# A change to a kernel

A Trainium2 kernel in Tile for eight cores. Each change is traced through the code before it is run; then its result is given, and at the end why.

## The inputs

From the reference program:

~~~python
kernel_name = 'mk_adaln_d1_jaxref_r4_969ac7'
_drawn_inputs = setup_float32
def setup_float32(seed: int=0):
    np.random.seed(seed)
    _w = jnp.asarray
    def _L0_attn_setup():
        import jax, jax.numpy as jnp
        import numpy as np
        HIDDEN = 512
        NUM_HEADS = 16
        HEAD_DIM = HIDDEN // NUM_HEADS
        RANK = 64
        BATCH = 1
        SEQ = 512
        key = jax.random.key(0)
        k1, k2, k3, k4, k5 = jax.random.split(key, 5)
        s_in = 0.02
        return {'hidden_states': jax.random.normal(k1, (BATCH, SEQ, HIDDEN), jnp.float32), 'Wq': jax.random.normal(k2, (RANK, HIDDEN), jnp.float32) * s_in, 'Wk': jax.random.normal(k3, (RANK, HIDDEN), jnp.float32) * s_in, 'Wv': jax.random.normal(k4, (HIDDEN, HIDDEN), jnp.float32) * s_in, 'Wo': jax.random.normal(k5, (HIDDEN, HIDDEN), jnp.float32) * s_in}
    _L0_attn_in = _L0_attn_setup()
    def _L0_ffn_setup():
        import math
        import jax, jax.numpy as jnp
        import numpy as np
        DIM = 512
        RANK = 8
        B, T = (4, 1024)
        def _orthogonal(key, n):
            a = jax.random.normal(key, (n, n), dtype=jnp.float32)
            q, r = jnp.linalg.qr(a)
            q = q * jnp.sign(jnp.diagonal(r))[None, :]
            return q
        key = jax.random.key(0)
        kx, kf = jax.random.split(key)
        x = jax.random.normal(kx, (B, T, DIM), dtype=jnp.float32)
        fkeys = jax.random.split(kf, RANK)
        factors = jnp.stack([_orthogonal(fkeys[r], DIM) * (r + 1) ** (-0.5) for r in range(RANK)])
        bias = jnp.zeros((DIM,), dtype=jnp.float32)
        return {'x': x, 'factors': factors, 'bias': bias}
    _L0_ffn_in = _L0_ffn_setup()
    _L0_c = _w((lambda *s: np.random.randn(*s).astype(np.float32) * 0.05)(4, 512))
    _L0_wmod = _w((lambda *s: np.random.randn(*s).astype(np.float32) * 0.05)(512, 6 * 512) * 512 ** (-0.5))
    _d = {'L0_attn_hidden_states': _L0_attn_in['hidden_states'], 'L0_attn_Wq': _L0_attn_in['Wq'], 'L0_attn_Wk': _L0_attn_in['Wk'], 'L0_attn_Wv': _L0_attn_in['Wv'], 'L0_attn_Wo': _L0_attn_in['Wo'], 'L0_ffn_factors': _L0_ffn_in['factors'], 'L0_ffn_bias': _L0_ffn_in['bias'], 'L0_c': _L0_c, 'L0_wmod': _L0_wmod}
    _x0 = _d['L0_attn_hidden_states']
    _d['L0_attn_hidden_states'] = jax.random.normal(jax.random.fold_in(jax.random.key(0), 1), (4, 1024, 512), dtype=_x0.dtype)
    del _x0
    return _d
def setup_float32(seed=0):
    import zlib
    import numpy as np
    out = dict(_drawn_inputs(seed))
    spreads = {'L0_ffn_bias': (0.0, 0.877)}
    factors = {'L0_attn_Wq': 7.96, 'L0_attn_Wk': 7.449, 'L0_attn_Wv': 7.243, 'L0_attn_Wo': 7.234}
    for name, (base, spread) in spreads.items():
        noise = np.random.default_rng([zlib.crc32(name.encode()), seed]).standard_normal(out[name].shape)
        drawn = base * np.exp(spread * noise) if base else spread * noise
        out[name] = jnp.asarray(drawn.astype(out[name].dtype))
    for name, factor in factors.items():
        out[name] = (out[name] * factor).astype(out[name].dtype)
    return out
def setup_inputs():
    return {k: jnp.asarray(v).astype(jnp.bfloat16) for k, v in setup_float32(0).items()}
~~~

## The kernel

This version passes the check below.

~~~python
from concourse import bass, mybir
from concourse.libnrt import (
    PhysicalAddress,
    get_dma_mask_from_physical,
    logical_to_physical_core_id,
)
from concourse.kernels.custom_comms.operand import DstId, remote_transfer
from concourse.masks import make_identity
F32 = mybir.dt.float32
BF16 = mybir.dt.bfloat16
F16 = mybir.dt.float16
ALU = mybir.AluOpType
ACTF = mybir.ActivationFunctionType
ET = mybir.EngineType
AX = mybir.AxisListType
P = 128
D = 512
EPS = 1e-5
MAX_SCALE = 64.0
def input_shard_spec():
    cores = ("core_a", "core_b", "hbm")
    return {
        "L0_attn_hidden_states": (("core_a", "core_b"), "hbm", None),
        "L0_attn_Wo": (("core_b", "hbm"), None),
        "L0_ffn_factors": (None, ("core_b", "hbm"), None),
        "L0_wmod": (None, cores),
    }
class Route:
    def __init__(self, arm):
        self.arm = arm
        self.rank = arm.logical % 8
        self.first = arm.logical - self.rank
    def phys(self, rank):
        return logical_to_physical_core_id(self.first + rank, self.arm.node_id_4)
    def mask(self, rank):
        return get_dma_mask_from_physical(self.arm.pa.phys, self.phys(rank))
    def mask_between(self, src, dst):
        return get_dma_mask_from_physical(self.phys(src), self.phys(dst))
    def dst(self, rank):
        pa = PhysicalAddress.from_phys(self.phys(rank))
        return DstId(rid=pa.rid, pnc=pa.pnc)
    def die_masks(self):
        first = self.rank - self.rank % 4
        taken, res = 0, {}
        for k in sorted(
            range(first, first + 4), key=lambda k: (bin(self.mask(k)).count("1"), k)
        ):
            free = self.mask(k) & ~taken
            mine = [e for e in range(16) if free >> e & 1][:4]
            assert len(mine) == 4
            res[k] = sum(1 << e for e in mine)
            taken |= res[k]
        return res
def split(mask, n):
    engines = [e for e in range(16) if mask >> e & 1]
    return [sum(1 << e for e in engines[k::n]) for k in range(n)]
def arms(tc, engines):
    for arm in tc.SwitchCoreId(engines, n=256):
        yield Route(arm)
def kernel(tc, ins, outs):
    nc = tc.nc
    with (
        tc.sbuf_pool(name="const", bufs=1) as cp,
        tc.sbuf_pool(name="work", bufs=2) as wp,
        tc.psum_pool(name="ps", bufs=1) as pp,
        tc.manual_schedule(
            engines={ET.PE, ET.Activation, ET.DVE, ET.Pool, ET.SP}
        ),
    ):
        build(tc, nc, ins, outs[0], cp, wp, pp)
def build(tc, nc, ins, out, cp, wp, pp):
    def ps(tag, shape, dt, name):
        return pp.tile(shape, dt, name=name, tag=tag)
    def sb(shape, dt, name):
        return cp.tile(shape, dt, name=name)
    c_sb = sb([4, D], BF16, "c_sb")
    x_sb = sb([P, 4, D], BF16, "x_sb")
    wm_sb = sb([P, 4, 384], BF16, "wm_sb")
    wqk_sb = sb([P, D], BF16, "wqk_sb")
    wo_sb = sb([P, D], BF16, "wo_sb")
    wv_sb = sb([P, 4, D], BF16, "wv_sb")
    f_sb = sb([P, 8, D], BF16, "f_sb")
    bias_sb = sb([P, D], BF16, "bias_sb")
    x_in = ins["L0_attn_hidden_states"]
    nc.scalar.dma_start(out=c_sb[:], in_=ins["L0_c"][:, :])
    nc.sync.dma_start(out=x_sb[:, 0, :], in_=x_in[0, 0:P, :])
    wm_in = ins["L0_wmod"][:, :].rearrange("(t p) c -> p t c", p=P)
    for t in (0, 2):
        nc.sync.dma_start(out=wm_sb[:, t : t + 2, :], in_=wm_in[:, t : t + 2, :])
    for t in range(1, 4):
        nc.sync.dma_start(out=x_sb[:, t, :], in_=x_in[0, t * P : (t + 1) * P, :])
    nc.sync.dma_start(out=wqk_sb[0:64, :], in_=ins["L0_attn_Wq"][:, :])
    nc.sync.dma_start(out=wqk_sb[64:128, :], in_=ins["L0_attn_Wk"][:, :])
    nc.sync.dma_start(out=wo_sb[:], in_=ins["L0_attn_Wo"][:, :])
    def load_wv(h):
        nc.sync.dma_start(
            out=wv_sb[:, :, h * 256 : (h + 1) * 256],
            in_=ins["L0_attn_Wv"][:, h * 256 : (h + 1) * 256].rearrange("(t p) d -> p t d", p=P),
        )
    load_wv(0)
    id_b = sb([P, P], BF16, "id_b")
    id_h = sb([P, P], F16, "id_h")
    ones_col = sb([P, 1], BF16, "ones_col")
    mhalf = sb([P, 4], F32, "mhalf")
    wake = sb([1, 1], F32, "wake")
    make_identity(nc, id_b[:])
    nc.vector.memset(wake[:], 0.0)
    nc.vector.memset(ones_col[:], 1.0)
    nc.vector.memset(mhalf[:], -0.5)
    nc.scalar.activation(wake[:], wake[:], ACTF.Exp)
    nc.vector.tensor_copy(id_h[:], id_b[:])
    zeros = sb([P, D], BF16, "zeros")
    nc.vector.memset(zeros[:], 0.0)
    def spin(n):
        idle_ps = ps("x", [P, D], F32, "idle_ps")
        for _ in range(n):
            nc.tensor.matmul(idle_ps[:], lhsT=id_b[:], rhs=zeros[:], start=True, stop=True)
    def load_factors(lo, hi):
        nc.vector.memset(f_sb[0:1, lo:hi, 0:1], 0.0)
        for g in range(lo, hi, 2):
            nc.sync.dma_start(
                out=f_sb[:, g : g + 2, :],
                in_=ins["L0_ffn_factors"][g : g + 2, :, :].rearrange("r d e -> d r e"),
            )
    mrow = sb([8, 384], F16, "mrow")
    wvo = sb([P, 4, 4, P], BF16, "wvo")
    fsum = sb([P, 4, D], BF16, "fsum")
    ka = [sb([65, D], F16, f"ka{h}") for h in range(2)]
    vp = [sb([P, 4, D], BF16, f"vp{h}") for h in range(2)]
    recv = sb([P, 8, 4, D], BF16, "recv")
    qa = sb([65, D], F16, "qa")
    kb = sb([P, D], F16, "kb")
    q2 = sb([P, D], F16, "q2")
    for h in range(2):
        nc.vector.memset(ka[h][64:65, :], MAX_SCALE)
    nc.vector.memset(recv[0:1, 1:8:3, :, 0:D:256], 0.0)
    nc.vector.memset(recv[0:1, 1:8:3, :, 1:D:256], 0.0)
    shared = [mrow, wvo, fsum, ka[1], kb, vp[1], recv]
    with tc.collective(
        replica_groups=[list(range(8))], shared_outs=[s[:] for s in shared], sems=25
    ) as cc:
        s_mod, s_f, s_k = cc.sems[0:3]
        s_wvo = cc.sems[3:5]
        s_v = cc.sems[5:8]
        s_o = cc.sems[8:24]
        s_l = cc.sems[24]
        spin(3)
        ct_ps = ps("r", [P, 4, 4], BF16, "ct_ps")
        for t in range(4):
            nc.tensor.transpose(
                ct_ps[:, t, :], c_sb[:, t * P : (t + 1) * P], id_b[0:4, 0:4]
            )
        ce = sb([P, 4, 4], F32, "ce")
        sct = sb([P, 4, 4, 2], BF16, "sct")
        nc.scalar.activation(ce[:], ct_ps[:], ACTF.Exp, scale=-1.0)
        st = sb([P, 4, 6], F32, "st")
        ag = sb([P, 4, 2], F32, "ag")
        rstd = sb([P, 4], F32, "rstd")
        ve = sb([P, 4], F32, "ve")
        xn = sb([P, 4, D], F16, "xn")
        ht = sb([P, 4, D], F16, "ht")
        tps = {}
        def stats(t):
            nc.vector.bn_stats(st[:, t, :], x_sb[:, t, :])
            nc.vector.bn_aggr(ag[:, t, :], st[:, t, :])
        def rsq(sl):
            nc.vector.tensor_scalar_add(ve[:, sl], ag[:, sl, 1], EPS)
            nc.gpsimd.tensor_tensor(
                out=rstd[:, sl], in0=ve[:, sl], in1=mhalf[:, sl], op=ALU.pow
            )
        def norm(t):
            nc.vector.tensor_scalar(
                out=xn[:, t, :], in0=x_sb[:, t, :], scalar1=ag[:, t, 0:1],
                scalar2=rstd[:, t : t + 1], op0=ALU.subtract, op1=ALU.mult,
            )
        def xpose(t):
            h = t // 2
            if t % 2 == 0:
                if h == 0:
                    tp = [ps(k, [P, 2, 2, P], F16, f"tp{k}") for k in "ox"]
                    where = (tp[0], 0), (tp[1], 0), (tp[0], 1), (tp[1], 1)
                else:
                    tp = [ps("s", [P, 4, 2, P], F16, "tps"), ps("y", [P, 1, 2, P], F16, "tpy")]
                    where = (tp[0], 0), (tp[1], 0), (tp[0], 1), (tp[0], 2)
                tps.update({(h, dt): tile[:, k, :, :] for dt, (tile, k) in enumerate(where)})
            for dt in range(4):
                nc.tensor.transpose(
                    tps[h, dt][:, t % 2, :], xn[:, t, dt * P : (dt + 1) * P], id_h[:]
                )
        nc.vector.bn_stats(st[:, 0, :], x_sb[:, 0, :])
        nc.vector.tensor_scalar_add(ce[:], ce[:], 1.0)
        nc.vector.reciprocal(ce[:], ce[:])
        nc.vector.bn_aggr(ag[:, 0, :], st[:, 0, :])
        rsq(slice(0, 1))
        nc.vector.tensor_tensor(
            out=sct[:], in0=ct_ps[:].unsqueeze(3).to_broadcast([P, 4, 4, 2]),
            in1=ce[:].unsqueeze(3).to_broadcast([P, 4, 4, 2]), op=ALU.mult,
        )
        spin(2)
        m_ps = ps("y", [8, 384], F32, "m_ps")
        for t in range(4):
            nc.tensor.matmul(
                m_ps[:], lhsT=sct[:, t, :, :].rearrange("p b k -> p (b k)"),
                rhs=wm_sb[:, t, :], start=t == 0, stop=t == 3,
            )
        spin(2)
        nc.vector.bn_stats(st[:, 1, :], x_sb[:, 1, :])
        nc.vector.bn_stats(st[:, 2, :], x_sb[:, 2, :])
        nc.vector.bn_aggr(ag[:, 1, :], st[:, 1, :])
        nc.vector.memset(wv_sb[0:1, 0:1, 256:257], 0.0)
        load_wv(1)
        nc.vector.bn_aggr(ag[:, 2, :], st[:, 2, :])
        mv = sb([8, 384], F16, "mv")
        nc.scalar.copy(mv[:], m_ps[:])
        inc = cc.remote_dma_broadcast_einops(
            mrow[:], mv[:], remote_sem=s_mod, rearrange="R S c -> S R c"
        )
        cc.wait_inc(s_mod, inc, acquire=[mrow[:]])
        rsq(slice(1, 3))
        load_factors(0, 4)
        nc.vector.bn_stats(st[:, 3, :], x_sb[:, 3, :])
        norm(0)
        nc.vector.bn_aggr(ag[:, 3, :], st[:, 3, :])
        rsq(slice(3, 4))
        wot = sb([P, 4, P], BF16, "wot")
        wot_ps = ps("s", [P, 4, P], BF16, "wot_ps")
        for ft in range(4):
            nc.tensor.transpose(wot_ps[:, ft, :], wo_sb[:, ft * P : (ft + 1) * P], id_b[:])
        nc.scalar.copy(wot[:], wot_ps[:])
        wqkt = sb([P, 4, P], BF16, "wqkt")
        wq_ps = ps("y", [P, 4, P], BF16, "wq_ps")
        for t in range(4):
            nc.tensor.transpose(wq_ps[:, t, :], wqk_sb[:, t * P : (t + 1) * P], id_b[:])
        nbias = sb([P, 1], F32, "nbias")
        nc.vector.scalar_tensor_tensor(
            out=nbias[:], in0=ag[:, 2, 0:1], scalar=-1.0, in1=rstd[:, 2:3], op0=ALU.mult,
            op1=ALU.mult,
        )
        nc.scalar.activation(
            xn[:, 2, :], x_sb[:, 2, :], ACTF.Identity, bias=nbias[:], scale=rstd[:, 2:3]
        )
        nc.scalar.copy(wqkt[:], wq_ps[:])
        norm(1)
        def send(pairs, local=None):
            for rt in arms(tc, [ET.Pool]):
                for to, src, dsts, sem in pairs:
                    if to == "die":
                        masks = rt.die_masks().items()
                    else:
                        peer = rt.rank ^ 1
                        masks = [(peer, m) for m in split(rt.mask(peer), len(dsts))]
                        assert sum(bin(m).count("1") for _, m in masks) == 16
                    cc.remote_dma_fused(
                        [
                            remote_transfer(
                                dst_ids=[rt.dst(k)], dma_engine_mask=m, remote_sem=sem.sem,
                                src=src, dst=dsts[n % len(dsts)](rt),
                            )
                            for n, (k, m) in enumerate(masks)
                        ],
                        local_sem=local,
                    )
        wvo_my = sb([P, 4, P], BF16, "wvo_my")
        def fuse(h, tag):
            w_ps = ps(tag, [P, 2, P], F32, f"wvo_ps{h}")
            for k in range(2):
                dt = h * 2 + k
                for ft in range(4):
                    nc.tensor.matmul(
                        w_ps[:, k, :], lhsT=wv_sb[:, ft, dt * P : (dt + 1) * P],
                        rhs=wot[:, ft, :], start=ft == 0, stop=ft == 3,
                    )
            return w_ps
        def send_fused(h, w_ps):
            dts = slice(h * 2, h * 2 + 2)
            nc.scalar.copy(wvo_my[:, dts, :], w_ps[:])
            send([("die", wvo_my[:, dts, :], [lambda rt: wvo[:, rt.rank % 4, dts, :]], s_wvo[h])], s_l)
            cc.wait_inc(s_wvo[h], 16, acquire=[wvo[:, :, dts, :]])
        mc_ps = ps("r", [P, 8, 3], F32, "mc_ps")
        mc = mc_ps[:].rearrange("p a b -> p (a b)")
        def columns():
            for b in range(3):
                nc.tensor.matmul(
                    mc_ps[:, :, b], lhsT=mrow[:, b * P : (b + 1) * P], rhs=id_h[0:8, 0:8],
                    start=True, stop=True,
                )
        gs = sb([8, 384], BF16, "gs")
        ga = sb([8, 384], BF16, "ga")
        mcol = sb([P, 4, 4], F32, "mcol")
        xpose(0)
        send_fused(0, fuse(0, "t"))
        columns()
        xpose(1)
        nc.vector.tensor_scalar(
            out=gs[:], in0=mrow[:], scalar1=0.0, scalar2=-0.5, op0=ALU.is_ge, op1=ALU.add
        )
        nc.gpsimd.tensor_tensor(out=ga[:], in0=mrow[:], in1=gs[:], op=ALU.mult)
        norm(3)
        nc.vector.tensor_scalar_add(mcol[:, 0, :], mc[:, 4:8], 1.0)
        nc.vector.tensor_copy(mcol[:, 1, :], mc[:, 0:4])
        load_factors(4, 6)
        xpose(2)
        xpose(3)
        w_ps1 = fuse(1, "t")
        def mod(dt, h):
            nc.vector.tensor_scalar(
                out=ht[:, dt, h * 256 : (h + 1) * 256], in0=tps[h, dt],
                scalar1=mcol[:, 0, dt : dt + 1], scalar2=mcol[:, 1, dt : dt + 1],
                op0=ALU.mult, op1=ALU.add,
            )
        def mod_act(dt, h):
            nc.scalar.activation(
                ht[:, dt, h * 256 : (h + 1) * 256], tps[h, dt],
                ACTF.Identity, bias=mcol[:, 1, dt : dt + 1], scale=mcol[:, 0, dt : dt + 1],
            )
        qk_ps = [ps(tag, [P, 256], F32, f"qk_ps{tag}") for tag in ("o", "x")]
        v_t = {}
        def project(t, dts=range(4)):
            if t not in v_t:
                v_t[t] = ps("tyor"[t], [P, 4, P], F32, f"v_ps{t}")
            for dt in dts:
                nc.tensor.matmul(
                    v_t[t][:], lhsT=ht[:, dt, t * P : (t + 1) * P], rhs=wvo[:, :, dt, :],
                    start=dt == 0, stop=dt == 3,
                )
        asked = [0, 0]
        def queries(h, dts):
            for dt in dts:
                asked[h] += 1
                nc.tensor.matmul(
                    qk_ps[h][:], lhsT=wqkt[:, dt, :], rhs=ht[:, dt, h * 256 : (h + 1) * 256],
                    start=asked[h] == 1, stop=asked[h] == 4,
                )
        f_my = sb([P, D], BF16, "f_my")
        f4 = sb([P, 4, D], F16, "f4")
        f2 = sb([P, 2, D], F16, "f2")
        def add(out_ap, a, b, eng=nc.vector):
            eng.tensor_tensor(out=out_ap, in0=a, in1=b, op=ALU.add)
        g_bc = [sb([P, D], BF16, f"g_bc{k}") for k in range(2)]
        def gate_row(k, ch, part, eng=nc.sync):
            first = ch * D // 384
            cut = 384 * (first + 1) - ch * D
            if part == 0:
                dst, src, n = slice(0, cut), ga[first : first + 1, 384 - cut :], cut
            else:
                dst, src, n = slice(cut, D), ga[first + 1 : first + 2, 0 : D - cut], D - cut
            eng.dma_start(out=g_bc[k][:, dst], in_=src.unsqueeze(1).to_broadcast([1, P, n]))
        mod(0, 0)
        mod_act(1, 0)
        mod(2, 0)
        mod_act(3, 0)
        mod_act(1, 1)
        send_fused(1, w_ps1)
        mod(0, 1)
        mod(2, 1)
        mod(3, 1)
        nc.vector.tensor_scalar(
            out=ga[:], in0=ga[:], scalar1=0.125, scalar2=4.0, op0=ALU.max, op1=ALU.mult
        )
        nc.vector.tensor_scalar(
            out=mcol[:, 2, :], in0=mc[:, 16:20], scalar1=1.0, scalar2=8.0 ** -0.5,
            op0=ALU.add, op1=ALU.mult,
        )
        nc.vector.tensor_tensor(out=ga[:], in0=ga[:], in1=gs[:], op=ALU.mult)
        nc.vector.tensor_scalar(
            out=mcol[:, 3, :], in0=mc[:, 12:16], scalar1=0.0, scalar2=8.0 ** -0.5,
            op0=ALU.add, op1=ALU.mult,
        )
        load_factors(6, 8)
        gate_row(0, 2, 0)
        gate_row(0, 2, 1)
        queries(0, (0, 2, 1, 3))
        queries(1, (0, 2))
        queries(1, (3, 1))
        project(0, (0,))
        def evac(eng, dst, lo, h, to=0):
            o, a = dst[to : to + 64, h * 256 : (h + 1) * 256], qk_ps[h][lo : lo + 64, :]
            if eng is nc.scalar:
                eng.copy(o, a)
            else:
                eng.tensor_copy(o, a)
        add(f4[:, 0:2, :], f_sb[:, 0:2, :], f_sb[:, 2:4, :])
        evac(nc.scalar, ka[0], 64, 0)
        evac(nc.scalar, ka[0], 64, 1)
        evac(nc.scalar, qa, 0, 0)
        evac(nc.scalar, q2, 0, 0, 64)
        project(1, (0,))
        project(0, (1,))
        project(1, (1,))
        send(
            [
                (
                    "peer", ka[0][0:64, :],
                    [lambda rt: ka[1][0:64, :], lambda rt: kb[64:128, :]], s_k,
                ),
            ]
        )
        cc.wait_inc(s_k, 16, acquire=[ka[1][0:64, :], kb[64:128, :]])
        gate_row(1, 5, 0)
        gate_row(1, 5, 1)
        nc.vector.memset(bias_sb[0:1, 0:1], 0.0)
        nc.sync.dma_start(
            out=bias_sb[:], in_=ins["L0_ffn_bias"][:].unsqueeze(0).to_broadcast([P, D])
        )
        evac(nc.scalar, qa, 0, 1)
        evac(nc.scalar, q2, 0, 1, 64)
        cbsb = sb([P, 4, P], F16, "cbsb")
        def cb_rows():
            nc.gpsimd.tensor_scalar(
                out=cbsb[:, :, 0:64], in0=mcol[:, 2, :].unsqueeze(2).to_broadcast([P, 4, 64]),
                scalar1=1.0 / D, scalar2=None, op0=ALU.mult,
            )
            nc.gpsimd.tensor_copy(
                cbsb[:, :, 64:128], mcol[:, 3, :].unsqueeze(2).to_broadcast([P, 4, 64])
            )
        add(f4[:, 2:4, :], f4[:, 0:2, :], f_sb[:, 4:6, :])
        add(f2[:, 0, :], f4[:, 2, :], f4[:, 3, :], nc.gpsimd)
        def values(t):
            if t not in v_t:
                project(t)
            nc.vector.tensor_tensor(
                out=vp[0][:, t, :], in0=v_t[t][:].rearrange("p a b -> p (a b)"), in1=g_bc[0][:],
                op=ALU.mult,
            )
        def send_values(lo, hi, sem):
            send([("peer", vp[0][:, lo:hi, :], [lambda rt: vp[1][:, lo:hi, :]], sem)], s_l)
            cc.wait_inc(sem, 16, acquire=[vp[1][:, lo:hi, :]])
        s_t = {}
        nms, pts, o_t, r_t, x2s, x2bs, rs2s, h2s = {}, {}, {}, {}, {}, {}, {}, {}
        def scores(i):
            s_ps = ps("sttt"[i], [P, 2, D], F32, f"s_ps{i}")
            for h, (q, k, rows) in enumerate(
                ((qa, ka[0], slice(0, 64)), (q2, kb, slice(64, 128)))
            ):
                nc.tensor.matmul(
                    s_ps[:, h, :], lhsT=q[rows, i * P : (i + 1) * P], rhs=k[rows, :],
                    start=True, stop=True,
                )
            s_t[i] = s_ps
        def row_max(i):
            nm = nms[i] = wp.tile([P, 1], BF16, name="nm")
            nc.vector.tensor_reduce(
                out=nm[:], in_=s_t[i][:], axis=AX.XY, op=ALU.max, negate=True
            )
        def shift(i):
            rows = ps("xoox"[i], [P, P], F32, f"shift_ps{i}")
            nc.tensor.matmul(
                rows[:], lhsT=nms[i][:].to_broadcast([P, P]), rhs=id_b[:], start=True, stop=True
            )
            nc.scalar.mul(qa[64:65, i * P : (i + 1) * P], rows[0:1, :], 1.0 / MAX_SCALE)
        t_t, rinvs = {}, {}
        def probs(i, jts=range(8), tag="s"):
            if i not in pts:
                pts[i] = wp.tile([P, 8, P], BF16, name="pt")
            t_ps = ps(tag, [P, len(jts), P], F32, f"t_ps{i}_{jts[0]}")
            t_t.update({(i, jt): (t_ps, k) for k, jt in enumerate(jts)})
            for k, jt in enumerate(jts):
                nc.tensor.matmul(
                    t_ps[:, k, :], lhsT=ka[jt // 4][:, (jt % 4) * P : (jt % 4 + 1) * P],
                    rhs=qa[:, i * P : (i + 1) * P], start=True, stop=True,
                )
        def exps(i, jts=range(8)):
            lo, hi = jts[0], jts[-1] + 1
            t_ps, k = t_t[i, lo]
            nc.scalar.activation(
                pts[i][:, lo:hi, :], t_ps[:, k : k + hi - lo, :], ACTF.Exp
            )
        sums = {}
        def row_sum(i):
            e = wp.tile([P, 2, D], BF16, name="e")
            sums[i] = wp.tile([P, 1], F32, name="rsum")[:]
            nc.scalar.activation(
                e[:], s_t[i][:], ACTF.Exp, bias=nms[i][:], accum_out=sums[i]
            )
        def row_sum_pe(i):
            r_ps = ps("yox"[i], [P, 1], F32, f"r_ps{i}")
            for jt in range(8):
                nc.tensor.matmul(
                    r_ps[:], lhsT=pts[i][:, jt, :], rhs=ones_col[:], start=jt == 0, stop=jt == 7
                )
            sums[i] = r_ps[:]
        def row_inv(i):
            rinvs[i] = wp.tile([P, 1], F32, name="rinv")
            nc.vector.reciprocal(rinvs[i][:], sums[i])
        def piece(cols):
            return {
                None: slice(0, D), 0: slice(0, 256), 1: slice(256, D), 2: slice(256, 384),
                3: slice(384, D),
            }[cols]
        def attend(i, jts, cols=None):
            if (i, cols) not in o_t:
                tag = "oy"[cols] if i == 2 else "r st"[cols] if i == 3 else "xr"[i]
                o_t[i, cols] = ps(tag, [P, D], F32, f"o_ps{i}_{cols}")
            sl = piece(cols)
            for jt in jts:
                nc.tensor.matmul(
                    o_t[i, cols][:, sl], lhsT=pts[i][:, jt, :], rhs=vp[jt // 4][:, jt % 4, sl],
                    start=jt == 0, stop=jt == 7,
                )
        def resid(i, cols=None):
            sl = piece(cols)
            if i not in x2s:
                x2s[i] = wp.tile([P, D], F16, name="x2", bufs=3)
            nc.vector.scalar_tensor_tensor(
                out=x2s[i][:, sl], in0=o_t[i, cols][:, sl], scalar=rinvs[i][:],
                in1=x_sb[:, i, sl], op0=ALU.mult, op1=ALU.add,
            )
        st2s, ag2s = {}, {}
        def half_stats(i, h):
            if i not in st2s:
                st2s[i] = wp.tile([P, i, 6], F32, name=f"st2_{i}")
            nc.vector.bn_stats(st2s[i][:, max(h - 1, 0) if i == 3 else h, :], x2s[i][:, piece(h)])
        def full_stats(i):
            st2s[i] = wp.tile([P, 1, 6], F32, name="st1")
            nc.vector.bn_stats(st2s[i][:, 0, :], x2s[i][:])
        def add_eps(i, eng=nc.vector):
            eng.tensor_scalar_add(st2s[i][:, 0, 2:3], st2s[i][:, 0, 2:3], D * EPS)
        moments = {}
        def moment(i, k):
            junk = wp.tile([P, D], F16, name="junk")
            moments[i, k] = wp.tile([P, 1], F32, name=f"moment{k}")
            nc.scalar.activation(
                junk[:], x2s[i][:], (ACTF.Identity, ACTF.Square)[k], accum_out=moments[i, k][:],
                scale=(1.0 / D, D ** -0.5)[k],
            )
        def mean_squared(i):
            m = moments[i, 0]
            moments[i, 2] = wp.tile([P, 1], F32, name="msq")
            nc.vector.scalar_tensor_tensor(
                out=moments[i, 2][:], in0=m[:], scalar=-1.0, in1=m[:], op0=ALU.mult,
                op1=ALU.mult,
            )
        def variance(i):
            ag2s[i] = wp.tile([P, 2], F32, name="ag2")
            nc.vector.tensor_scalar(
                out=ag2s[i][:, 1:2], in0=moments[i, 2][:], scalar1=moments[i, 1][:],
                scalar2=EPS, op0=ALU.add, op1=ALU.add,
            )
        def aggregate(i):
            ag2s[i] = wp.tile([P, 2], F32, name="ag2")
            nc.vector.bn_aggr(ag2s[i][:], st2s[i][:])
        def inv_std(i):
            rs2s[i] = wp.tile([P, 1], F32, name="rs2")
            nc.gpsimd.tensor_tensor(
                out=rs2s[i][:], in0=ag2s[i][:, 1:2], in1=mhalf[:, 0:1], op=ALU.pow
            )
        def rest(i, cols=slice(0, D), part=None):
            part = b1_bc if part is None else part
            src = x2bs if i in x2bs and i == 0 else x2s
            if i not in x2bs:
                x2bs[i] = wp.tile([P, D], F32, name="x2b", bufs=3)
            nc.gpsimd.tensor_tensor(
                out=x2bs[i][:, cols], in0=src[i][:, cols], in1=part[:, cols], op=ALU.add
            )
        t2s = {}
        def turn(i, dts=range(4), tag="x"):
            t2 = ps(tag, [P, 4, P], F16, f"t2_{i}_{dts[0]}")
            if i not in h2s:
                h2s[i] = wp.tile([P, 4, P], F16, name="h2")
            lo, hi = dts[0], dts[-1] + 1
            for dt in dts:
                nc.tensor.transpose(t2[:, dt, :], x2s[i][:, dt * P : (dt + 1) * P], id_h[:])
            t2s[i, lo] = t2
        def copy_turned(i, dts=range(4)):
            lo, hi = dts[0], dts[-1] + 1
            nc.scalar.copy(h2s[i][:, lo:hi, :], t2s[i, lo][:, lo:hi, :])
        outr = out[:, :, :].rearrange("b (h t p) d -> (b h) t p d", h=2, t=4)
        def mix(i, y, dts, cols=slice(0, D)):
            for dt in dts:
                nc.tensor.matmul(
                    y[:, cols], lhsT=h2s[i][:, dt, :], rhs=fc[:, dt, cols],
                    start=dt == 0, stop=dt == 3,
                )
        full, left, right = slice(0, D), slice(0, 256), slice(256, D)
        def finish(i, y, cols=slice(0, D)):
            nc.vector.scalar_tensor_tensor(
                out=recv[:, 0, i, cols], in0=y[:, cols], scalar=rs2s[i][:],
                in1=x2bs[i][:, cols], op0=ALU.mult, op1=ALU.add,
            )
        def finish_halves(i, y):
            finish(i, y, left)
            finish(i, y, right)
        def halves(i):
            return [(left, s_o[4 * i : 4 * i + 2]), (right, s_o[4 * i + 2 : 4 * i + 4])]
        def pieces(i):
            return [
                (i, cols, sem, lo, hi)
                for cols, sems in halves(i) for sem, lo, hi in ((sems[0], 1, 4), (sems[1], 4, 8))
            ]
        def gather(i, parts, local=None, after=None):
            for rt in arms(tc, [ET.Pool]):
                for cols, sems in parts if rt.rank else ():
                    sem = sems[rt.rank // 4 if len(sems) == 2 else 0]
                    cc.remote_dma_fused(
                        [
                            remote_transfer(
                                dst_ids=[rt.dst(0)], dma_engine_mask=rt.mask(0),
                                remote_sem=sem.sem, src=recv[:, 0, i, cols],
                                dst=recv[:, rt.rank, i, cols],
                            )
                        ],
                        local_sem=local,
                    )
                if after:
                    sem, many, srcs = after
                    n = 16 * many
                    if rt.rank:
                        srcs = srcs + [recv[:, 0, 0:3, :]]
                        n += 6 * bin(rt.mask(0)).count("1")
                    cc.wait_inc(sem, n, acquire_for_writing=srcs, block_collective=True)
        def store(pieces):
            for rt in arms(tc, [ET.Pool, ET.SP]):
                for i, cols, sem, lo, hi in () if rt.rank else pieces:
                    first = max(lo, 1)
                    n = sum(bin(rt.mask_between(s, 0)).count("1") for s in range(first, hi))
                    if n:
                        cc.wait_inc(sem, n, acquire=[recv[:, first:hi, i, cols]])
                    nc.sync.dma_start(
                        out=outr[lo:hi, i, :, cols].rearrange("r p d -> p r d"),
                        in_=recv[:, lo:hi, i, cols],
                    )
        fs = sb([P, 4, D], BF16, "fs")
        fg = sb([P, 4, D], BF16, "fg")
        fc = sb([P, 4, D], BF16, "fc")
        cm = sb([P, D], BF16, "cm")
        bb = sb([P, D], F32, "bb")
        bg = sb([P, D], F32, "bg")
        b1_bc = sb([P, D], F32, "b1_bc")
        def gain(t):
            if t == 2:
                nc.scalar.activation(
                    fs[:, t, :], fg[:, t, :], ACTF.Identity, scale=mcol[:, 2, t : t + 1]
                )
                return
            eng = nc.gpsimd if t == 3 else nc.vector
            eng.tensor_scalar(
                out=fs[:, t, :], in0=fg[:, t, :], scalar1=mcol[:, 2, t : t + 1],
                scalar2=None, op0=ALU.mult,
            )
        def centre(t):
            nc.vector.tensor_tensor(
                out=fc[:, t : t + 2, :], in0=fs[:, t : t + 2, :],
                in1=cm[:].unsqueeze(1).to_broadcast([P, 2, D]), op=ALU.subtract,
            )
        scores(0)
        row_max(0)
        project(2, (0,))
        project(0, (2,))
        project(1, (2,))
        project(0, (3,))
        project(1, (3,))
        add(f2[:, 1, :], f_sb[:, 6, :], f_sb[:, 7, :])
        add(f_my[:], f2[:, 0, :], f2[:, 1, :])
        values(0)
        send([("die", f_my[:], [lambda rt: fsum[:, rt.rank % 4, :]], s_f)], s_l)
        cc.wait_inc(s_f, 16, acquire=[fsum[:]])
        cb_rows()
        project(2, (1,))
        shift(0)
        project(2, (2, 3))
        probs(0)
        for jts in (range(4), range(4, 8)):
            exps(0, jts)
        values(1)
        send_values(0, 2, s_v[0])
        project(3, (0, 1))
        scores(1)
        project(3, (2, 3))
        values(2)
        send_values(2, 3, s_v[1])
        row_max(1)
        attend(0, (0, 1, 2))
        nc.gpsimd.tensor_tensor(out=bg[:], in0=bias_sb[:], in1=g_bc[1][:], op=ALU.mult)
        values(3)
        send_values(3, 4, s_v[2])
        row_sum_pe(0)
        nc.vector.tensor_tensor(
            out=fg[:], in0=fsum[:], in1=g_bc[1][:].unsqueeze(1).to_broadcast([P, 4, D]),
            op=ALU.mult,
        )
        row_inv(0)
        row_sum(1)
        row_inv(1)
        attend(0, (4, 5, 3))
        shift(1)
        attend(0, (6,))
        scores(2)
        probs(1)
        for t in (3, 2, 0, 1):
            gain(t)
        exps(1)
        row_max(2)
        cm_ps = ps("y", [P, D], F32, "cm_ps")
        for t in range(4):
            nc.tensor.matmul(
                cm_ps[:], lhsT=cbsb[:, t, :], rhs=fg[:, t, :], start=t == 0, stop=t == 3
            )
        attend(0, (7,))
        nc.scalar.copy(cm[0:64, :], cm_ps[0:64, :])
        nc.scalar.copy(cm[64:128, :], cm_ps[0:64, :])
        resid(0)
        shift(2)
        attend(1, range(4))
        nc.scalar.copy(bb[0:64, :], cm_ps[64:128, :])
        nc.scalar.copy(bb[64:128, :], cm_ps[64:128, :])
        turn(0)
        copy_turned(0)
        full_stats(0)
        centre(0)
        add_eps(0)
        centre(2)
        aggregate(0)
        rest(0, part=bg)
        rest(0, part=bb)
        inv_std(0)
        nc.gpsimd.tensor_tensor(out=b1_bc[:], in0=bb[:], in1=bg[:], op=ALU.add)
        probs(2)
        exps(2)
        row_sum(2)
        attend(1, range(4, 8))
        resid(1)
        y_0 = ps("y", [P, D], F32, "y_0")
        mix(0, y_0, range(4))
        finish_halves(0, y_0)
        gather(0, halves(0), s_l)
        turn(1, tag="r")
        moment(1, 0)
        copy_turned(1)
        moment(1, 1)
        attend(2, (0, 1), 0)
        scores(3)
        attend(2, range(2, 8), 0)
        rest(1)
        row_inv(2)
        mean_squared(1)
        row_max(3)
        row_sum(3)
        variance(1)
        inv_std(1)
        resid(2, 0)
        half_stats(2, 0)
        y_1 = ps("r", [P, D], F32, "y_1")
        mix(1, y_1, range(4))
        attend(2, range(3), 1)
        shift(3)
        finish_halves(1, y_1)
        gather(1, halves(1), s_l)
        rest(2, left)
        add_eps(2)
        store([(0, full, None, 0, 1)] + pieces(0) + [(1, full, None, 0, 1)])
        attend(2, range(3, 8), 1)
        turn(2, range(0, 2), "x")
        probs(3, range(4))
        copy_turned(2, range(0, 2))
        resid(2, 1)
        rest(2, right)
        probs(3, range(4, 8), "o")
        turn(2, range(2, 4), "y")
        copy_turned(2, range(2, 4))
        exps(3, range(4))
        exps(3, range(4, 8))
        half_stats(2, 1)
        aggregate(2)
        inv_std(2)
        y_2 = ps("x", [P, D], F32, "y_2")
        mix(2, y_2, range(4))
        attend(3, range(8), 0)
        row_inv(3)
        finish_halves(2, y_2)
        resid(3, 0)
        gather(2, halves(2), s_l)
        store(pieces(1) + [(2, full, None, 0, 1)])
        rest(3, left)
        attend(3, range(8), 2)
        resid(3, 2)
        half_stats(3, 0)
        attend(3, range(8), 3)
        turn(3, range(0, 2))
        copy_turned(3, range(0, 2))
        resid(3, 3)
        add_eps(3, nc.gpsimd)
        rest(3, right)
        half_stats(3, 2)
        half_stats(3, 3)
        aggregate(3)
        inv_std(3)
        y_l = ps("y", [P, D], F32, "y_l")
        y_r = ps("o", [P, D], F32, "y_r")
        turn(3, range(2, 4), "r")
        copy_turned(3, range(2, 4))
        mix(3, y_l[:], range(0, 2), left)
        mix(3, y_r[:], range(0, 2), right)
        mix(3, y_l[:], range(2, 4), left)
        mix(3, y_r[:], range(2, 4), right)
        finish(3, y_l[:], left)
        finish(3, y_r[:], right)
        gather(3, halves(3), after=(s_l, 6, [wvo_my[:], f_my[:], vp[0][:]]))
        store(pieces(2) + [(3, full, None, 0, 1)] + pieces(3))
        arrived = [
            mrow[0:1, 0:2], wvo[0:1, 0, 0, 0:2], wvo[0:1, 0, 2, 0:2],
            fsum[0:1, 0, 0:2], ka[1][0:1, 0:2], kb[64:65, 0:2], vp[1][0:1, 0, 0:2],
            vp[1][0:1, 2, 0:2], vp[1][0:1, 3, 0:2],
        ]
        arrived += [
            recv[0:1, src, i, lo : lo + 2] for i in range(4) for lo in (0, 256) for src in (1, 4)
        ]
        for ap in arrived:
            nc.values_load(
                ap.bitcast(mybir.dt.int32), engines=[ET.SP],
                skip_runtime_bounds_check_because="the value is not used",
            )
~~~

## The check

Each version is built for the chip and then run in the instruction-level simulator with its race detector on. The run must end, and the outputs must be finite and agree with the reference within bounds. A version can fail by a data race, a semaphore race, a deadlock, NaN or inf, wrong values, a read of memory that it has not written, or a refusal by the build. The simulator fills memory that was never written with NaN and refuses most reads of bytes that still belong to an earlier tile. Tile gives a tile its slot at its first write; tiles of one tag take their slots in the order in which the code first writes them, while other ready work may be reordered; a deadlock over slots is found when the kernel is built.

## Change 1, to the kernel above

~~~diff
--- before.py
+++ after.py
@@ -89,9 +89,9 @@
         nc.sync.dma_start(out=wm_sb[:, t : t + 2, :], in_=wm_in[:, t : t + 2, :])
     for t in range(1, 4):
         nc.sync.dma_start(out=x_sb[:, t, :], in_=x_in[0, t * P : (t + 1) * P, :])
+    nc.sync.dma_start(out=wo_sb[:], in_=ins["L0_attn_Wo"][:, :])
     nc.sync.dma_start(out=wqk_sb[0:64, :], in_=ins["L0_attn_Wq"][:, :])
     nc.sync.dma_start(out=wqk_sb[64:128, :], in_=ins["L0_attn_Wk"][:, :])
-    nc.sync.dma_start(out=wo_sb[:], in_=ins["L0_attn_Wo"][:, :])
     def load_wv(h):
         nc.sync.dma_start(
             out=wv_sb[:, :, h * 256 : (h + 1) * 256],
@@ -231,6 +231,7 @@
         wq_ps = ps("y", [P, 4, P], BF16, "wq_ps")
         for t in range(4):
             nc.tensor.transpose(wq_ps[:, t, :], wqk_sb[:, t * P : (t + 1) * P], id_b[:])
+        nc.scalar.copy(wqkt[:], wq_ps[:])
         nbias = sb([P, 1], F32, "nbias")
         nc.vector.scalar_tensor_tensor(
             out=nbias[:], in0=ag[:, 2, 0:1], scalar=-1.0, in1=rstd[:, 2:3], op0=ALU.mult,
@@ -239,7 +240,6 @@
         nc.scalar.activation(
             xn[:, 2, :], x_sb[:, 2, :], ACTF.Identity, bias=nbias[:], scale=rstd[:, 2:3]
         )
-        nc.scalar.copy(wqkt[:], wq_ps[:])
         norm(1)
         def send(pairs, local=None):
             for rt in arms(tc, [ET.Pool]):
@@ -288,16 +288,16 @@
         ga = sb([8, 384], BF16, "ga")
         mcol = sb([P, 4, 4], F32, "mcol")
         xpose(0)
+        columns()
         send_fused(0, fuse(0, "t"))
-        columns()
         xpose(1)
         nc.vector.tensor_scalar(
             out=gs[:], in0=mrow[:], scalar1=0.0, scalar2=-0.5, op0=ALU.is_ge, op1=ALU.add
         )
         nc.gpsimd.tensor_tensor(out=ga[:], in0=mrow[:], in1=gs[:], op=ALU.mult)
-        norm(3)
         nc.vector.tensor_scalar_add(mcol[:, 0, :], mc[:, 4:8], 1.0)
         nc.vector.tensor_copy(mcol[:, 1, :], mc[:, 0:4])
+        norm(3)
         load_factors(4, 6)
         xpose(2)
         xpose(3)
@@ -740,19 +740,22 @@
         resid(2, 0)
         half_stats(2, 0)
         y_1 = ps("r", [P, D], F32, "y_1")
-        mix(1, y_1, range(4))
+        mix(1, y_1, range(4), left)
         attend(2, range(3), 1)
         shift(3)
-        finish_halves(1, y_1)
-        gather(1, halves(1), s_l)
+        finish(1, y_1, left)
+        gather(1, halves(1)[:1], s_l)
         rest(2, left)
         add_eps(2)
         store([(0, full, None, 0, 1)] + pieces(0) + [(1, full, None, 0, 1)])
         attend(2, range(3, 8), 1)
+        mix(1, y_1, range(4), right)
         turn(2, range(0, 2), "x")
         probs(3, range(4))
         copy_turned(2, range(0, 2))
         resid(2, 1)
+        finish(1, y_1, right)
+        gather(1, halves(1)[1:], s_l)
         rest(2, right)
         probs(3, range(4, 8), "o")
         turn(2, range(2, 4), "y")
~~~

### Trace

1. Hunks in order.
   - (a) The `wo_sb` load moves ahead of the two `wqk_sb` loads on the SP queue.
   - (b, c) `nc.scalar.copy(wqkt[:], wq_ps[:])` moves ahead of the `nbias` op and the ScalarE `Identity` activation. Tag "y".
   - (d) `columns()` moves ahead of `send_fused(0, fuse(0, "t"))`. `norm(3)` moves after the two `mcol` writes. Tags "r" and "t".
   - (e) Row tile 1: `mix`, `finish` and `gather` are split into left and right. The right `mix` goes after `attend(2, range(3, 8), 1)`, and the right `finish` and `gather` go after `resid(2, 1)`. This touches `y_1` (tag "r"), `recv[:, 0, 1, :]`, `s_o[4:8]` and `s_l`.

2. Hunk (a). The readers are the transposes into `wot_ps` and `wq_ps`, both later in the code. The moved DMA writes another tile than the two `wqk_sb` loads, and Tile puts a completion wait before each reader. This closes.

3. Hunks (b, c). Does the copy find its source written? The four transposes into `wq_ps` stand directly above it. ScalarE now waits for them before writing `xn[:, 2, :]`. Those transposes need only `wqk_sb`, `id_b` and the "y" slot, last held by `m_ps`, which `nc.scalar.copy(mv[:], m_ps[:])` read earlier on the same engine. No cycle.

4. Hunk (d), `columns()`. It reads `mrow`, which arrives under `cc.wait_inc(s_mod, inc, acquire=[mrow[:]])`, well above. Its slot "r" follows `ct_ps`, last read by the `sct` op. PE now waits for the broadcast before `fuse(0)`. Could a peer's broadcast depend on this core's `fuse`? It depends on `mv`, which comes from `m_ps`, with no `wvo` input. No cycle.

5. Hunk (d), `norm(3)`. `xn[:, 3, :]` is first read in `xpose(3)`, still below. The `mcol` writes ahead of it need `mc`, whose matmuls precede `xpose(1)` on PE. `xpose(1)` needs `norm(1)`, earlier on VectorE. Closed.

6. Hunk (e), PSUM. The left `mix` has `start=dt == 0`, and so does the right one, in the same bank. By the Trainium skill's PSUM page a first matmul clears bits across the bank but not the data. The left group ended at `dt == 3`, so its sums stay intact. `finish(1, y_1, left)` reads the bank that the right `mix` writes; Tile serializes two engines on one bank of a tensor, and the finish is earlier in the code. No collision.

7. Slots. `y_1` now lives until `finish(1, y_1, right)`. The next "r" tile is `o_t[3, 0]`, first written by `attend(3, range(8), 0)`, below. The right finish needs the right `mix`, `rs2s[1]` and `x2bs[1]`, none of which needs a later "r" tile. `h2s[1]` is read by the right `mix`; with two buffers, `h2s[2]` takes the slot of `h2s[0]`, and `h2s[3]` is written later. No slot cycle.

8. Semaphore counts. `halves(1)[:1]` and `[1:]` send the same two halves once each. The local total stays 3 row tiles × 2 halves = 6 sends, matching `n += 6 * bin(rt.mask(0)).count("1")`. `pieces(1)` is stored after both gathers. Counts hold.

9. Rank 0's own rows. Who reads `recv[:, 0, 1, 256:512]`, and when? Between the halves stands `store([(0, full, None, 0, 1)] + pieces(0) + [(1, full, None, 0, 1)])`. For its last entry, `lo = 0`, `hi = 1`, `first = 1`, the range is empty, `n = 0` and there is no wait. It then issues `in_=recv[:, 0:1, 1, 0:512]`. The left columns come from `finish(1, y_1, left)`, above. The right columns come from `finish(1, y_1, right)`, which is now below the store.

10. Could something else have written those bytes? The `recv` memsets take `1:8:3`, that is sources 1, 4 and 7, partition 0 only; source 0 is left out. Remote gathers write `recv[:, rt.rank, ...]` for nonzero ranks. `finish(0, ...)` writes row tile 0. `recv` is a single-buffer const tile written once per region. So at the store the right half of row tile 1 has no writer on any of the 128 partitions.

11. Could Tile delay the store? Dependencies follow code order: the later `finish` becomes a write after this read and waits for the DMA. The order is thus fixed the wrong way round, without a race. No later store rewrites it: the next is `pieces(1) + [(2, full, None, 0, 1)]`, and `pieces(1)` starts at source 1. The output block for rank 0, row tile 1, columns 256 to 511 keeps what the early DMA read.

12. Ranking. Everything but step 9 closes. The fault is certain on every schedule: rank 0's store reads 256 columns of `recv` never written, which the simulator holds as NaN. The forecast is a failure as a read of unwritten memory.

Verdict before the run: it reads memory that it has not written, or goes out of bounds (chance of passing: 3 in 100).

### Result

The version read memory that it had not written, or went out of bounds.

~~~text
concourse.bass_interp.WorkerFailure: Worker process crashed during simulation: 1 (exit code 1)
Worker 1 raised RuntimeError: Attempt to read data for sbuf tensor recv_147 (id: 27) accessed memory that's partially uninitialized
~~~

## Trying a fix

Step 9 found this fault: `recv_147` in the message is the tile `recv`, and "partially uninitialized" fits the entry `(1, full, None, 0, 1)`, whose columns 256 to 511 are unwritten. The repair stores `left` there and `right` after `finish(1, y_1, right)`, keeping the split. Worker 1 names a process, not proven a rank.

~~~diff
--- before.py
+++ after.py
@@ -748,5 +748,5 @@
         rest(2, left)
         add_eps(2)
-        store([(0, full, None, 0, 1)] + pieces(0) + [(1, full, None, 0, 1)])
+        store([(0, full, None, 0, 1)] + pieces(0) + [(1, left, None, 0, 1)])
         attend(2, range(3, 8), 1)
         mix(1, y_1, range(4), right)
@@ -773,5 +773,5 @@
         resid(3, 0)
         gather(2, halves(2), s_l)
-        store(pieces(1) + [(2, full, None, 0, 1)])
+        store([(1, right, None, 0, 1)] + pieces(1) + [(2, full, None, 0, 1)])
         rest(3, left)
         attend(3, range(8), 2)
~~~

Each own-row store now follows the finish that writes its columns, and the two halves cover columns 0 to 511 once. Both entries have an empty source range, so no semaphore count changes; no tile is added. The left store and right finish touch disjoint columns. The remaining risk is a second fault hidden by the crash, in the split mix that shares one PSUM bank or in the moved copies, but the trace closes those. Chance of passing: 92 in 100.

The patched version passed the check.

The run confirms that the rank 0 read of `recv` was the fault and that no second fault in the check lay behind it; the patched version was not run on a chip. The patch cures the fault and keeps the split `mix`, `finish` and `gather`. It gives up the single full-width store of rank 0's own row tile 1: rank 0 issues one more DMA, and the store of the right half stands below `gather(2, halves(2), s_l)` in the code. No hunk was tested alone.

## Why change 1 failed

The deciding rule is Tile's: dependencies follow code order, so a read placed before its only writer gets no dependency on it. Before the change `finish_halves(1, y_1)` stood above the store and wrote both halves of the row tile. A chip would be harmed too (not run): the DMA copies whatever those SBUF bytes hold to the output block of rank 0, and no later store rewrites it.

The trace in hindsight. The forecast was right. Step 9 decided it, step 10 ruled out every other writer, and step 11 rightly saw that the later finish could only wait for the read. One remark in step 10 is too broad: "written once per region" does not hold for the few memset elements of sources 1, 4 and 7, which the remote gathers write again on rank 0; source 0 is not affected. Recounted: the memset sources 1, 4 and 7; 3 row tiles × 2 halves = 6 local sends; "r" as the tag of `o_t[3, 0]`; `pieces(1)` starting at source 1. The patched version keeps the split `mix`, `finish` and `gather` and the reordered loads, and its pass supports the closings in steps 2 to 8 for the simulator only.

To carry over. When a computation is split and its second half moved down, look for every reader of the moved half, or of the whole result, left between the halves, including a local store whose wait count comes to zero.
